# A change to a kernel

A Trainium2 kernel in Tile for eight cores. Each change is traced through the code before it is run; then its result is given, and at the end why.

## The inputs

From the reference program:

~~~python
kernel_name = 'mk_seq_preln_d1_jaxref_r8_008e20'
~~~

The reference program's inputs, by name, type and shape, before any split over the cores:

~~~text
L0_attn_x: bfloat16 [32, 256, 128]
L0_attn_W_in: bfloat16 [512, 128]
L0_attn_conv_w: bfloat16 [256, 1, 4]
L0_attn_conv_b: bfloat16 [256]
L0_attn_W_gate: bfloat16 [96, 256]
L0_attn_W_delta: bfloat16 [256, 64]
L0_attn_delta_bias: bfloat16 [256]
L0_attn_A_log: bfloat16 [256, 16]
L0_attn_D: bfloat16 [256]
L0_attn_W_out: bfloat16 [128, 256]
L0_ffn_gate_w: bfloat16 [8, 128]
L0_ffn_w_gate: bfloat16 [8, 128, 176]
L0_ffn_w_up: bfloat16 [8, 128, 176]
L0_ffn_w_down: bfloat16 [8, 176, 128]
L0_ffn_sw_gate: bfloat16 [128, 352]
L0_ffn_sw_up: bfloat16 [128, 352]
L0_ffn_sw_down: bfloat16 [352, 128]
~~~

## The kernel

This version passes the check below.

~~~python
import numpy as np
import ml_dtypes
import concourse.bass as bass
from concourse import mybir
from concourse.kernels.custom_comms.mesh import tile_mesh_allgather_device
ALU = mybir.AluOpType
AF = mybir.ActivationFunctionType
BF = mybir.dt.bfloat16
F32 = mybir.dt.float32
AX = mybir.AxisListType.X
CORES = ("core_a", "core_b", "hbm")
GROUPS = [list(range(8))]
H2 = 2
NG = 2
S = 16
E = 8
FE = 176
NF = E * FE
NSH = 352
def input_shard_spec():
    return {"L0_attn_x": (CORES, None, None)}
def kernel(tc, ins, outs):
    nc = tc.nc
    out = outs[0][:, :, :]
    V, G, A, PE, SP = nc.vector, nc.gpsimd, nc.scalar, nc.tensor, nc.sync
    I = {k[3:]: v[(slice(None),) * len(v.shape)] for k, v in ins.items()}
    x_d = I["attn_x"]
    cst = np.zeros((128, 192), np.float32)
    cst[:, :128] = np.eye(128)
    cst[:, 128:] = np.tile(np.eye(64), (2, 1))
    cst_d = nc.inline_tensor(cst.astype(ml_dtypes.bfloat16), name="cst")
    with (
        tc.tile_pool(name="w", bufs=1) as wp,
        tc.tile_pool(name="act", bufs=1) as ap,
        tc.tile_pool(name="rot", bufs=2) as rp,
        tc.tile_pool(name="dr", bufs=1, space=bass.MemoryType.DRAM) as dp,
        tc.tile_pool(name="psx", bufs=2, space=bass.MemoryType.PSUM) as px,
        tc.tile_pool(name="psm", bufs=3, space=bass.MemoryType.PSUM) as pm,
        tc.tile_pool(name="psy", bufs=1, space=bass.MemoryType.PSUM) as py,
    ):
        def mm_bank(name, dt=F32, cols=512):
            return pm.tile([128, cols], dt, name=name, tag="mm")
        xt = [wp.tile([128, 4, 128], BF, name=f"x{g}") for g in range(NG)]
        xgd = x_d.rearrange("n (t b) d -> (n t) (b d)", b=4)
        cs = wp.tile([128, 192], BF, name="cs")
        ident = cs[:, :128]
        win = wp.tile([128, 4, 128], BF, name="win")
        cw = wp.tile([128, 2, 4], BF, name="cw")
        wg_ = wp.tile([96, 256], BF, name="wgate")
        wd_ = wp.tile([128, 2, 64], BF, name="wdelta")
        cols = wp.tile([128, 3, 2], BF, name="cols")
        alog = wp.tile([128, 2, S], BF, name="alog")
        wo_ = wp.tile([128, 256], BF, name="wout")
        gw_ = wp.tile([8, 128], BF, name="gw")
        SP.dma_start(out=xt[0][:].rearrange("p b d -> p (b d)"), in_=xgd[:128])
        A.dma_start(out=cs[:], in_=cst_d[:, :])
        SP.dma_start(out=win[:], in_=I["attn_W_in"].rearrange("(a p) d -> p a d", p=128))
        A.dma_start(out=cw[:], in_=I["attn_conv_w"].rearrange("(a p) o k -> p a (o k)", p=128))
        SP.dma_start(out=alog[:], in_=I["attn_A_log"].rearrange("(a p) s -> p a s", p=128))
        SP.dma_start(out=xt[1][:].rearrange("p b d -> p (b d)"), in_=xgd[128:])
        SP.dma_start(out=wg_[:], in_=I["attn_W_gate"])
        SP.dma_start(out=wd_[:], in_=I["attn_W_delta"].rearrange("(a p) r -> p a r", p=128))
        SP.dma_start(out=gw_[:], in_=I["ffn_gate_w"])
        SP.dma_start(out=wo_[:], in_=I["attn_W_out"])
        for i, nm_ in enumerate(("attn_conv_b", "attn_delta_bias", "attn_D")):
            G.dma_start(out=cols[:, i], in_=I[nm_].rearrange("(a p) -> p a", p=128))
        xr = wp.tile([128, 4, 2, 128], BF, name="xr")
        wg = wp.tile([128, 14 * 128], BF, name="wg")
        wu = wp.tile([128, 14 * 128], BF, name="wu")
        wdn = wp.tile([128, 14, 128], BF, name="wdn")
        def load_late():
            SP.dma_start(out=xr[:].rearrange("p n c d -> p n (c d)"), in_=x_d.rearrange("n (t c) d -> t n (c d)", c=2))
            SP.dma_start(out=wu[:, :NF].rearrange("d (e f) -> d e f", e=E),
                         in_=I["ffn_w_up"].rearrange("e d f -> d e f"))
            SP.dma_start(out=wu[:, NF:NF + NSH], in_=I["ffn_sw_up"])
            for j in range(11):
                for e, z in segs[j]:
                    if z is not None:
                        lo = max(128 * j, e * FE)
                        hi = min(128 * j + 128, (e + 1) * FE)
                        SP.dma_start(out=wuz[:, z, lo - 128 * j:hi - 128 * j],
                                     in_=I["ffn_w_up"][e, :, lo - e * FE:hi - e * FE])
            SP.dma_start(out=wg[:, :NF].rearrange("d (e f) -> d e f", e=E),
                         in_=I["ffn_w_gate"].rearrange("e d f -> d e f"))
            SP.dma_start(out=wg[:, NF:NF + NSH], in_=I["ffn_sw_gate"])
            SP.dma_start(out=wdn[:, :11, :], in_=I["ffn_w_down"].rearrange("e f d -> (e f) d")
                         .rearrange("(j p) d -> p j d", p=128))
            SP.dma_start(out=wdn[:, 11:13, :], in_=I["ffn_sw_down"][:256].rearrange("(j p) d -> p j d", p=128))
            SP.dma_start(out=wdn[:96, 13, :], in_=I["ffn_sw_down"][256:])
        xnT = [ap.tile([128, 2, 259], BF, name=f"xnT{g}") for g in range(NG)]
        u = [ap.tile([128, 2, 2, 256], BF, name=f"u{g}") for g in range(NG)]
        so = [ap.tile([128, 2, 2, 256], BF, name=f"so{g}") for g in range(NG)]
        dl = [ap.tile([128, 2, 2, 256], BF, name=f"dl{g}") for g in range(NG)]
        du = [ap.tile([128, 2, 2, 256], BF, name=f"du{g}") for g in range(NG)]
        duT = [ap.tile([128, 4, 2, 128], BF, name=f"duT{g}") for g in range(NG)]
        dgb = [ap.tile([128, 4, S, 64], BF, name=f"dgb{g}") for g in range(NG)]
        cbc = [ap.tile([128, 2, S, 256], BF, name=f"cbc{g}") for g in range(NG)]
        yg = [ap.tile([128, 2, 256], BF, name=f"yg{n}") for n in range(4)]
        NFB = 20
        fb = [ap.tile([128, 2, 2, 256], BF, name=f"fb{i}") for i in range(NFB)]
        bT = [ap.tile([128, 4, S], BF, name=f"bT{g}") for g in range(NG)]
        npow = wp.tile([128, 4], F32, name="npow")
        colf = wp.tile([128, 3, 2], F32, name="colf")
        wint = wp.tile([128, 4, 256], BF, name="wint")
        wot = wp.tile([128, 2, 128], BF, name="wot")
        wbc = wp.tile([128, 2, 32], BF, name="wbc")
        wz = wp.tile([128, 2, 256], BF, name="wz")
        nega = wp.tile([128, 2, S], F32, name="nega")
        ddiag = wp.tile([128, 2, 128], BF, name="ddiag")
        def ln_stats(src, nb):
            st = rp.tile([128, nb, 6], F32, name="st")
            mv = rp.tile([128, nb, 2], F32, name="mv")
            for b in range(nb):
                V.bn_stats(out=st[:, b, :], in_=src[:, b, :])
            for b in range(nb):
                V.bn_aggr(out=mv[:, b, :], in_=st[:, b, :])
            ve = rp.tile([128, nb], F32, name="ve")
            V.tensor_scalar(out=ve[:], in0=mv[:, :, 1], scalar1=1e-5, scalar2=None, op0=ALU.add)
            rs = rp.tile([128, nb], F32, name="rs")
            G.tensor_tensor(out=rs[:], in0=ve[:], in1=npow[:, :nb], op=ALU.pow)
            return mv, rs
        def normalise(dst, src, mv, rs, nb, eng):
            if eng is A:
                nm = rp.tile([128, nb], F32, name="nm")
                V.scalar_tensor_tensor(out=nm[:], in0=mv[:, :, 0], scalar=-1.0, in1=rs[:], op0=ALU.mult, op1=ALU.mult)
            for b in range(nb):
                if eng is A:
                    A.activation(dst[:, b, :], src[:, b, :], AF.Identity, scale=rs[:, b:b + 1], bias=nm[:, b:b + 1])
                else:
                    V.tensor_scalar(out=dst[:, b, :], in0=src[:, b, :], scalar1=mv[:, b, 0:1], scalar2=rs[:, b:b + 1],
                                    op0=ALU.subtract, op1=ALU.mult)
        wout = wp.tile([128, 2, 128], BF, name="woutT")
        gwc = wp.tile([128, 2, 8], BF, name="gwc")
        wog = wp.tile([128, 2, 2, 8], BF, name="wog")
        xrT = wp.tile([128, 4, 2, 128], BF, name="xrT")
        segs = []
        nsplit = 0
        for j in range(11):
            e0 = (128 * j) // FE
            e1 = (128 * j + 127) // FE
            if e0 == e1:
                segs.append([(e0, None)])
            else:
                segs.append([(e0, nsplit), (e1, nsplit + 1)])
                nsplit += 2
        wuz = wp.tile([128, nsplit, 128], BF, name="wuz")
        gh = wp.tile([8, 2, 128], BF, name="gh")
        def prep_router_rows():
            gs = wp.tile([8, 1], F32, name="gs")
            V.tensor_reduce(out=gs[:], in_=gw_[:], axis=AX, op=ALU.add)
            V.tensor_scalar(out=gs[:], in0=gs[:], scalar1=1.0 / 128, scalar2=None, op0=ALU.mult)
            gf = wp.tile([8, 128], F32, name="gf")
            V.tensor_scalar(out=gf[:], in0=gw_[:], scalar1=gs[:], scalar2=None, op0=ALU.subtract)
            V.tensor_copy(out=gh[:, 0, :], in_=gf[:])
            V.tensor_tensor(out=gh[:, 1, :], in0=gf[:], in1=gh[:, 0, :], op=ALU.subtract)
        def prep_router_T():
            pt = bank("pd", "pt1", BF)
            for i in range(2):
                PE.transpose(pt[:, 256 + 8 * i:264 + 8 * i], gh[:, i, :], ident[:8, :8])
            for a in range(2):
                PE.transpose(pt[:, a * 128:(a + 1) * 128], wo_[:, a * 128:(a + 1) * 128], ident)
            return pt
        def prep_router_evac(pt):
            V.tensor_copy(out=gwc[:], in_=pt[:, 256:272].rearrange("p (i e) -> p i e", i=2))
            V.tensor_copy(out=wout[:], in_=pt[:, :256].rearrange("p (a h) -> p a h", a=2))
        def prep_router():
            prep_router_rows()
            yield
            ptr = prep_router_T()
            yield
            prep_router_evac(ptr)
        def prep_late():
            pw = mm_bank("pw")
            for a in range(2):
                for i in range(2):
                    PE.matmul(pw[:, a * 8:a * 8 + 8], wo_[:, a * 128:(a + 1) * 128], gwc[:, i, :], start=(i == 0), stop=(i == 1))
            yield
            for a in range(2):
                V.tensor_copy(out=wog[:, a, 0, :], in_=pw[:, a * 8:a * 8 + 8])
            for a in range(2):
                V.tensor_tensor(out=wog[:, a, 1, :], in0=pw[:, a * 8:a * 8 + 8], in1=wog[:, a, 0, :], op=ALU.subtract)
            for n in range(4):
                px_ = mm_bank("pxr", BF, 1024)
                for c in range(2):
                    PE.transpose(px_[:, c * 128:(c + 1) * 128], xr[:, n, c, :], ident)
                A.copy(xrT[:, n].rearrange("p c t -> p (c t)"), px_[:, :256])
                yield
        def spread_b(eng, g, s0, s1, bs=range(4)):
            n = s1 - s0
            for b in bs:
                eng.tensor_tensor(out=dgb[g][:, b, s0:s1],
                                  in0=cs[:, 128:].unsqueeze(1).broadcast_to([128, n, 64]),
                                  in1=bT[g][:, b, s0:s1].unsqueeze(2).broadcast_to([128, n, 64]), op=ALU.mult)
        def quarter(t, b):
            return t.rearrange("p q (t b) -> p b (q t)", b=4)[:, b, :]
        zero = wp.tile([128, 512], BF, name="zero")
        def bank(tag, name, dt=F32):
            pool, bufs = {"mm": (pm, 3), "x": (px, 2), "y": (py, 2), "pd": (py, 1)}[tag]
            return pool.tile([128, 512 if dt is F32 else 1024], dt, name=name, tag=tag, bufs=bufs)
        def input_stage():
            V.memset(zero[:], 0.0)
            V.memset(npow[:], -0.5)
            wps = bank("pd", "warm")
            def warm(n):
                for _ in range(n):
                    PE.matmul(wps[:], zero[:, :128], zero[:], start=True, stop=True)
            warm(9)
            G.memset(xnT[0][:, :, 0:3], 0.0)
            G.memset(xnT[1][:, :, 0:3], 0.0)
            for i in range(8):
                G.memset(fb[i][:, :, :, 0:1], 0.0)
            G.memset(wg[:, NF + NSH:], 0.0)
            G.memset(wu[:, NF + NSH:], 0.0)
            G.memset(wdn[96:, 13, :], 0.0)
            A.activation(nega[:], alog[:], AF.Exp)
            dmy = rp.tile([128, 1], F32, name="dmy")
            A.activation(dmy[:], zero[:, 0:1], AF.Silu)
            cwf = rp.tile([128, 2, 4], F32, name="cwf")
            dg = []
            for a in range(2):
                d_ = rp.tile([128, 4, 128], BF, name="dgk")
                dg.append(d_)
            def wint_diag(a):
                for k in range(4):
                    V.tensor_scalar(out=dg[a][:, k, :], in0=ident, scalar1=cwf[:, a, k:k + 1], scalar2=None, op0=ALU.mult)
            def wint_mm(a):
                ps = bank("mm", "ps_wint")
                PE.matmul(ps[:], win[:, a, :], dg[a][:].rearrange("p k h -> p (k h)"), start=True, stop=True)
                return ps[:].rearrange("p (k h) -> p k h", k=4)
            tp = bank("y", "tpx", BF)
            def to_hidden(g, xn):
                o = tp[:, 512 * g:512 * g + 512]
                for b in range(4):
                    PE.transpose(o[:, b * 128:(b + 1) * 128], xn[:, b, :], ident)
                (A.copy if g == 0 else V.tensor_copy)(xnT[g][:, :, 3:].rearrange("p q (t b) -> p q b t", b=4),
                                                      o.rearrange("p (b q t) -> p q b t", b=4, q=2))
            mv0, rs0 = ln_stats(xt[0], 4)
            V.tensor_copy(out=cwf[:], in_=cw[:])
            wint_diag(0)
            G.tensor_copy(out=colf[:], in_=cols[:])
            G.tensor_scalar(out=nega[:], in0=nega[:], scalar1=-1.0, scalar2=0.0, op0=ALU.mult, op1=ALU.add)
            pt2 = bank("y", "pt2", BF)
            for a in range(2):
                PE.transpose(pt2[:, 512 + a * 128:512 + (a + 1) * 128], win[:, 2 + a, :], ident)
            pw0 = wint_mm(0)
            A.copy(wint[:, :, 0:128], pw0)
            warm(2)
            xn0 = rp.tile([128, 4, 128], BF, name="xn", bufs=1)
            normalise(xn0, xt[0], mv0, rs0, 4, V)
            to_hidden(0, xn0)
            wint_diag(1)
            pw1 = wint_mm(1)
            A.copy(wint[:, :, 128:256], pw1)
            for a in range(2):
                PE.transpose(pt2[:64, a * 128:(a + 1) * 128], wd_[:, a, :], ident)
            for a in range(2):
                PE.transpose(pt2[:, 256 + a * 96:256 + a * 96 + 96], wg_[:, a * 128:(a + 1) * 128], ident[:96, :96])
            wdt = wp.tile([64, 256], BF, name="wdt")
            A.copy(wdt[:], pt2[:64, :256])
            mv1, rs1 = ln_stats(xt[1], 4)
            G.memset(wuz[:], 0.0)
            for i in range(8, NFB):
                G.memset(fb[i][:, :, :, 0:1], 0.0)
            conv(0, 0, "x")
            conv_act(0, 0)
            V.tensor_copy(out=wot[:], in_=pt2[:, 512:768].rearrange("p (a h) -> p a h", a=2))
            V.tensor_copy(out=wbc[:], in_=pt2[:, 256:448].rearrange("p (a h) -> p a h", a=2)[:, :, 64:96])
            psd = bank("mm", "psd")
            for a in range(2):
                PE.matmul(psd[:, a * 256:(a + 1) * 256], wg_[:64, a * 128:(a + 1) * 128], wdt[:], start=True, stop=True)
            V.tensor_copy(out=wz[:], in_=psd[:].rearrange("p (a h) -> p a h", a=2))
            conv(0, 1, "x")
            conv_act(0, 1)
            xn1 = rp.tile([128, 4, 128], BF, name="xn", bufs=1)
            normalise(xn1, xt[1], mv1, rs1, 4, V)
            to_hidden(1, xn1)
            warm(2)
            for a in range(2):
                V.tensor_scalar(out=ddiag[:, a, :], in0=ident, scalar1=colf[:, 2, a:a + 1], scalar2=None, op0=ALU.mult)
            delta(0, "x")
            pb, pc = bc_mm(0)
            conv(1, 0, "mm")
            conv(1, 1, "mm")
            bc_evac(0, pb, pc)
            spread_b(V, 0, 0, 2)
            spread_b(G, 0, 4, 8)
            softplus(0)
            delta_u(0, 0)
            spread_b(V, 0, 2, 4)
            transpose_du(0, 0, "pd")
            spread_b(G, 0, 8, 10)
            load_late()
        pus = {}
        def conv(g, a, tag):
            pu = bank(tag, "pu")
            for k in range(4):
                PE.matmul(pu[:], wint[:, k, a * 128:(a + 1) * 128], xnT[g][:, :, k:k + 256],
                          start=(k == 0), stop=(k == 3))
            pus[g, a] = pu
        def conv_act(g, a):
            A.activation(u[g][:, a].rearrange("p q t -> p (q t)"), pus.pop((g, a))[:], AF.Silu, bias=colf[:, 0, a:a + 1])
        pzs = {}
        def delta(g, tag, ms=(0, 1)):
            for m in ms:
                pz = bank(tag, "pz")
                for a in range(2):
                    PE.matmul(pz[:], wz[:, a, m * 128:(m + 1) * 128], u[g][:, a].rearrange("p q t -> p (q t)"),
                              start=(a == 0), stop=(a == 1))
                pzs[g, m] = pz
        def delta_u(g, m):
            V.tensor_tensor(out=du[g][:, m], in0=dl[g][:, m], in1=u[g][:, m], op=ALU.mult)
        def softplus(g, ms=(0, 1)):
            for m in ms:
                A.activation(dl[g][:, m].rearrange("p q t -> p (q t)"), pzs[g, m][:], AF.Softplus, bias=colf[:, 1, m:m + 1])
        def bc_mm(g):
            pc = bank("mm", "pc")
            for a in range(2):
                PE.matmul(pc[:S, :], wbc[:, a, 16:32], u[g][:, a].rearrange("p q t -> p (q t)"), start=(a == 0), stop=(a == 1))
            pb = bank("mm", "pb")
            for b in range(4):
                for a in range(2):
                    PE.matmul(pb[:, b * S:(b + 1) * S], quarter(u[g][:, a], b), wbc[:, a, :16],
                              start=(a == 0), stop=(a == 1))
            return pb, pc
        def bc_evac(g, pb, pc):
            csb = rp.tile([S, 2, 256], BF, name="csb")
            V.tensor_copy(out=csb[:], in_=pc[:S, :].rearrange("p (q t) -> p q t", q=2))
            V.tensor_copy(out=bT[g][:], in_=pb[:, :64].rearrange("p (b s) -> p b s", b=4))
            cdr = dp.tile([2, S, 256], BF, name=f"cdr{g}")
            SP.dma_start(out=cdr[:, :, :].rearrange("q s t -> s q t"), in_=csb[:])
            for i in range(4):
                for q in range(2):
                    SP.dma_start(out=cbc[g][:, q, 4 * i:4 * i + 4],
                                 in_=cdr[q, 4 * i:4 * i + 4].unsqueeze(0).broadcast_to([128, 4, 256]))
        def outgate(g, tags=("mm", "mm")):
            for a in range(2):
                po = bank(tags[a], "po")
                PE.matmul(po[:], wot[:, a, :], xnT[g][:, :, 3:], start=True, stop=True)
                A.activation(so[g][:, a].rearrange("p q t -> p (q t)"), po[:], AF.Silu)
        def transpose_du(g, a, tag):
            td = bank(tag, "td", BF)
            for b in range(4):
                PE.transpose(td[:, b * 128:(b + 1) * 128], quarter(du[g][:, a], b), ident)
            V.tensor_copy(out=duT[g][:, :, a, :], in_=td[:, :512].rearrange("p (b h) -> p b h", b=4))
        def first_group():
            yield
            delta_u(0, 1)
            yield
            transpose_du(0, 1, "pd")
            yield
            for s0 in (10, 12, 14):
                spread_b(G, 0, s0, s0 + 2)
                yield
                yield
            yield from prep_router()
        def second_group():
            conv_act(1, 0)
            conv_act(1, 1)
            outgate(0, ("mm", "pd"))
            yield
            yield
            yield
            pb, pc = bc_mm(1)
            yield
            bc_evac(1, pb, pc)
            outgate(1)
            yield
            for m in range(2):
                delta(1, "mm", (m,))
                yield
            softplus(1)
            hold[0] = False
            todo = [(V, s0, b0) for s0 in (0, 2) for b0 in (0, 2)] + [(G, s0, b0) for s0 in range(4, 16, 2) for b0 in (0, 2)]
            def piece(i):
                e, s0, b0 = todo[i]
                spread_b(e, 1, s0, s0 + 2, (b0, b0 + 1))
            for i in (4, 5, 6):
                piece(i)
                yield
            for m in range(2):
                delta_u(1, m)
            piece(7)
            yield
            for a in range(2):
                transpose_du(1, a, "mm")
                piece(8 + a)
                yield
            late = prep_late()
            for i in (0, 1, 2, 3, 10, 11, 12, 13, 14, 15):
                piece(i)
                next(late, None)
                yield
            for _ in late:
                yield
        hold = [False]
        fs = {}
        def exps(g):
            for a in range(2):
                for sp in range(8):
                    i = a * 8 + sp
                    f = fb[(16 * g + i) % NFB]
                    for s in range(2):
                        A.activation(f[:, :, s, 1:], dl[g][:, a, :, 1:], AF.Exp,
                                     scale=nega[:, a, 2 * sp + s:2 * sp + s + 1])
                        fs[g, a, sp] = f
                        yield
        chunks = [(n, a, sp) for a in range(2) for sp in range(8) for n in range(2)]
        chunks += [(n, a, sp) for n in (2, 3) for a in range(2) for sp in range(8)]
        K = len(chunks)
        xbs, chs, yps = {}, {}, {}
        def emit_x(k):
            n, a, sp = chunks[k]
            g, q = divmod(n, 2)
            xb = px.tile([128, 2, 256], F32, name="xb", tag="x")
            for b in range(4):
                PE.matmul(xb[:].rearrange("p s (t b) -> p s b t", b=4)[:, :, b, :], duT[g][64 * q:64 * q + 64, b, a, :],
                          dgb[g][64 * q:64 * q + 64, b, 2 * sp:2 * sp + 2, :], start=True, stop=True)
            xbs[k] = xb
        def emit_scan(k):
            n, a, sp = chunks[k]
            g, q = divmod(n, 2)
            hs = rp.tile([128, 2, 256], BF, name="hs", bufs=5)
            V.tensor_tensor_scan(out=hs[:].rearrange("p s t -> p (s t)"),
                                 data0=fs[g, a, sp][:, q].rearrange("p s t -> p (s t)"),
                                 data1=xbs.pop(k)[:].rearrange("p s t -> p (s t)"),
                                 initial=0.0, op0=ALU.mult, op1=ALU.add)
            ch = rp.tile([128, 2, 256], BF, name="ch", bufs=5)
            (V if k >= K - 2 or (k < 32 and k % 5 == 2) else G).tensor_tensor(out=ch[:], in0=hs[:], in1=cbc[g][:, q, 2 * sp:2 * sp + 2], op=ALU.mult)
            chs[k] = ch
        def emit_y(k):
            n, a, sp = chunks[k]
            g, q = divmod(n, 2)
            if sp == 0:
                yps[n, a] = py.tile([128, 256], F32, name="yp", tag="y", bufs=2)
                PE.matmul(yps[n, a][:], ddiag[:, a, :], u[g][:, a, q, :], start=True, stop=False)
            ch = chs.pop(k)
            for s in range(2):
                PE.matmul(yps[n, a][:], ident, ch[:, s, :], start=False, stop=(sp == 7 and s == 1))
        def emit_yg(k):
            n, a, sp = chunks[k]
            if sp == 7:
                g, q = divmod(n, 2)
                V.tensor_tensor(out=yg[n][:, a], in0=yps.pop((n, a))[:], in1=so[g][:, a, q], op=ALU.mult)
        def stage_c(n, fast):
            ygc = yg[n][:].rearrange("p a (t c) -> p a c t", c=2)
            def project(dst, close, part=(0, 1, 2)):
                for i in part:
                    for c in range(2):
                        if i == 0:
                            PE.matmul(dst[:, c, :], ident, xr[:, n, c, :], start=(c == 0), stop=False)
                        else:
                            PE.matmul(dst[:, c, :], ygc[:, i - 1, c, :], wout[:, i - 1, :], start=False,
                                      stop=(close and c == 1 and i == 2))
            def logits(dst, part=(0, 1, 2)):
                for k in part:
                    for c in range(2):
                        for i in range(2):
                            lhs, rhs = (xrT[:, n, c, :], gwc[:, i, :]) if k == 0 else (ygc[:, k - 1, c, :], wog[:, k - 1, i, :])
                            PE.matmul(dst[:, c * 8:c * 8 + 8], lhs, rhs, start=(k == 0 and c == 0 and i == 0),
                                      stop=(k == 2 and c == 1 and i == 1))
            pp = mm_bank("p1")
            p1 = pp[:, :256].rearrange("p (b d) -> p b d", b=2)
            pl = mm_bank("pl")[:, :16]
            if fast:
                project(p1, True, (0, 1))
                logits(pl, (0, 1))
                yield
                project(p1, True, (2,))
                logits(pl, (2,))
            else:
                project(p1, True)
                logits(pl)
            plv = pl.rearrange("p (b e) -> p b e", b=2)
            if fast:
                x1, lr = p1, plv
            else:
                x1 = rp.tile([128, 2, 128], F32, name="x1")
                lr = rp.tile([128, 2, 8], F32, name="lr")
                A.copy(x1[:], p1)
                A.copy(lr[:], plv)
                yield
            yield
            mv, rs = ln_stats(x1, 2)
            mx = rp.tile([128, 2, 8], F32, name="mx")
            for b in range(2):
                V.max(out=mx[:, b, :], in_=lr[:, b, :])
            mk = rp.tile([128, 2, 8], F32, name="mk")
            V.tensor_tensor(out=mk[:], in0=lr[:], in1=mx[:, :, 1:2].broadcast_to([128, 2, 8]), op=ALU.is_ge)
            yield
            if n < 2:
                yield
            ls = rp.tile([128, 2, 8], F32, name="ls")
            for b in range(2):
                V.tensor_scalar(out=ls[:, b, :], in0=lr[:, b, :], scalar1=mx[:, b, 0:1], scalar2=rs[:, b:b + 1],
                                op0=ALU.subtract, op1=ALU.mult)
            th = rp.tile([128, 2, 8], F32, name="th")
            A.activation(th[:], ls[:], AF.Tanh, scale=0.5)
            xn = rp.tile([128, 2, 128], BF, name="xn2")
            normalise(xn, x1, mv, rs, 2, V if fast else A)
            yield
            tp = mm_bank("tp2", BF, 1024)
            for b in range(2):
                PE.transpose(tp[:, b * 128:(b + 1) * 128], xn[:, b, :], ident)
            xT = rp.tile([128, 256], BF, name="xT")
            if not fast:
                A.copy(xT[:], tp[:, :256])
            om = rp.tile([128, 2, 8], F32, name="om")
            V.tensor_scalar(out=om[:], in0=th[:], scalar1=-1.0, scalar2=1.0, op0=ALU.mult, op1=ALU.add)
            V.reciprocal(out=om[:], in_=om[:])
            if fast:
                V.tensor_copy(out=xT[:], in_=tp[:, :256])
            ee = rp.tile([128, 2, 2, 8], F32, name="ee")
            V.scalar_tensor_tensor(out=ee[:, 1], in0=om[:], scalar=-0.5, in1=mk[:], op0=ALU.add, op1=ALU.mult)
            V.tensor_scalar(out=ee[:, 0], in0=om[:], scalar1=-0.5, scalar2=None, op0=ALU.add)
            if not fast:
                yield
            zz = rp.tile([128, 2, 2], F32, name="zz")
            V.tensor_reduce(out=zz[:], in_=ee[:], axis=AX, op=ALU.add)
            den = rp.tile([128, 2], F32, name="den")
            V.scalar_tensor_tensor(out=den[:], in0=zz[:, 0, :], scalar=1e-20, in1=zz[:, 1, :], op0=ALU.mult, op1=ALU.add)
            rd = rp.tile([128, 2], F32, name="rd")
            V.reciprocal(out=rd[:], in_=den[:])
            cm = rp.tile([128, 2, 8], BF, name="cm")
            V.scalar_tensor_tensor(out=cm[:], in0=ee[:, 1], scalar=2.5, in1=rd[:].unsqueeze(2).broadcast_to([128, 2, 8]),
                                   op0=ALU.mult, op1=ALU.mult)
            yield
            sgs, ups = {}, {}
            xc = rp.tile([128, 8, 256], BF, name="xc", bufs=2)
            hT = rp.tile([128, 14, 256], BF, name="hT")
            pds = []
            def start_down():
                pds.append(bank("pd", "pd")[:, :256].rearrange("p (c d) -> p c d", c=2))
                project(pds[0], False)
            def gate(jp):
                pg = mm_bank("pg")
                for i in range(2):
                    j = 2 * jp + i
                    PE.matmul(pg[:, i * 256:(i + 1) * 256], wg[:, j * 128:(j + 1) * 128], xT[:], start=True, stop=True)
                sg = rp.tile([128, 512], BF, name="sg", bufs=7)
                A.activation(sg[:], pg[:], AF.Silu)
                sgs[jp] = sg
            def up(jp, evac, tag="mm"):
                pu = bank(tag, "pup")
                for i in range(2):
                    j = 2 * jp + i
                    o = pu[:, i * 256:(i + 1) * 256]
                    if j >= 11:
                        PE.matmul(o, wu[:, j * 128:(j + 1) * 128], xT[:], start=True, stop=True)
                    else:
                        for z_, (e, z) in enumerate(segs[j]):
                            w = wu[:, j * 128:(j + 1) * 128] if z is None else wuz[:, z, :]
                            PE.matmul(o, w, xc[:, e, :], start=(z_ == 0), stop=(z_ == len(segs[j]) - 1))
                if evac:
                    us = rp.tile([128, 512], BF, name="us", bufs=3)
                    A.copy(us[:], pu[:])
                    pu = us
                ups[jp] = pu
            def glu(jp):
                V.tensor_tensor(out=hT[:, 2 * jp:2 * jp + 2, :].rearrange("p j t -> p (j t)"), in0=sgs.pop(jp)[:], in1=ups.pop(jp)[:], op=ALU.mult)
            def down(c, jps):
                for jp in jps:
                    for j in (2 * jp, 2 * jp + 1):
                        PE.matmul(pds[0][:, c, :], hT[:, j, c * 128:(c + 1) * 128], wdn[:, j, :], start=False,
                                  stop=(j == 11 and c == 1))
            if fast:
                gate(6)
                gate(0)
                up(6, False, "x")
                start_down()
                glu(6)
                def comb(e, tag):
                    pcb = bank(tag, "pcb")
                    for i in range(2):
                        for c in range(2):
                            PE.matmul(pcb[:, (2 * i + c) * 128:(2 * i + c + 1) * 128],
                                      cm[:, c, e + i:e + i + 1].broadcast_to([128, 128]), ident, start=True, stop=True)
                    V.tensor_tensor(out=xc[:, e:e + 2, :], in0=xT[:].unsqueeze(1).broadcast_to([128, 2, 256]),
                                    in1=pcb[:].rearrange("p (e t) -> p e t", e=2), op=ALU.mult)
                def down2(jp):
                    for c in range(2):
                        down(c, (jp,))
                comb(0, "x")
                comb(2, "y")
                gate(1)
                up(0, False, "x")
                glu(0)
                comb(4, "y")
                gate(2)
                up(1, False, "y")
                glu(1)
                comb(6, "x")
                gate(3)
                up(2, False, "y")
                glu(2)
                gate(4)
                down2(6)
                up(3, True, "x")
                gate(5)
                up(4, False, "x")
                up(5, True, "y")
                glu(4)
                glu(3)
                glu(5)
                for jp in (0, 1, 2, 4, 3, 5):
                    down2(jp)
            else:
                tcm = mm_bank("tcm", BF, 1024)
                for c in range(2):
                    PE.transpose(tcm[:8, c * 128:(c + 1) * 128], cm[:, c, :], ident)
                cmT = rp.tile([8, 256], BF, name="cmT")
                A.copy(cmT[:], tcm[:8, :256])
                cmd = dp.tile([8, 256], BF, name=f"cmd{n}")
                SP.dma_start(out=cmd[:], in_=cmT[:])
                cmb = rp.tile([128, 8, 256], BF, name="cmb", bufs=1)
                SP.dma_start(out=cmb[:], in_=cmd[:, :].unsqueeze(0).broadcast_to([128, 8, 256]))
                gate(6)
                gate(0)
                yield
                up(6, True)
                gate(1)
                gate(2)
                yield
                glu(6)
                gate(3)
                yield
                gate(4)
                gate(5)
                for e in (3, 4, 5, 6, 7):
                    G.tensor_tensor(out=xc[:, e:e + 1], in0=xT[:].unsqueeze(1), in1=cmb[:, e:e + 1], op=ALU.mult)
                for e0, e1 in ((0, 3),):
                    V.tensor_tensor(out=xc[:, e0:e1], in0=xT[:].unsqueeze(1).broadcast_to([128, e1 - e0, 256]),
                                    in1=cmb[:, e0:e1], op=ALU.mult)
                yield
                up(0, True)
                up(1, True)
                yield
                for jp in (2, 4):
                    up(jp, True)
                    up(jp + 1, True)
                    glu(jp - 2)
                    glu(jp - 1)
                    yield
                start_down()
                glu(4)
                glu(5)
                for c in range(2):
                    down(c, (6, 0))
                yield
                for c in range(2):
                    down(c, (1, 2, 3))
                yield
                for c in range(2):
                    down(c, (4, 5))
            res = rp.tile([128, 2, 128], BF, name="res")
            A.copy(res[:], pds[0])
            every = rp.tile([128, 8, 256], BF, name="every", bufs=1)
            tile_mesh_allgather_device(tc, every[:], res[:].rearrange("p c d -> p (c d)"), "R p f -> S p R f",
                                       replica_groups=GROUPS)
            SP.dma_start(out=out.rearrange("(r n) (t c) d -> n t r (c d)", n=4, c=2)[n], in_=every[:])
        def run(gen):
            for _ in gen:
                pass
        ET = mybir.EngineType
        with tc.manual_schedule(engines={ET.DVE, ET.Activation, ET.PE, ET.Pool}):
            input_stage()
            ex0, ex1 = exps(0), exps(1)
            def step(gen, n):
                for _ in range(n):
                    next(gen, None)
            step(ex0, 4)
            emit_x(0)
            BURST = 6
            side = []
            starts = {0: [first_group()], BURST: [second_group()], 34: [stage_c(0, False)], 38: [stage_c(1, False)], 51: [stage_c(2, False)]}
            LAG = 3
            for k in range(K):
                if k + 1 < K:
                    emit_x(k + 1)
                if k == BURST:
                    hold[0] = True
                if not hold[0]:
                    for _ in range(2):
                        if next(ex0, True) is True:
                            next(ex1, None)
                if k < K:
                    emit_scan(k)
                if k >= LAG:
                    emit_y(k - LAG)
                if k >= LAG + 1:
                    emit_yg(k - LAG - 1)
                side += starts.get(k, [])
                for gen in list(side):
                    try:
                        next(gen)
                    except StopIteration:
                        side.remove(gen)
            last = stage_c(3, True)
            for k in range(K - LAG, K):
                if k == K - 1:
                    next(last)
                emit_y(k)
            emit_yg(K - 1)
            while next(last, True) is None:
                for gen in side:
                    next(gen, None)
            for gen in side:
                run(gen)
~~~

## The check

Each version is built for the chip and then run in the instruction-level simulator with its race detector on. The run must end, and the outputs must be finite and agree with the reference within bounds. A version can fail by a data race, a semaphore race, a deadlock, NaN or inf, wrong values, a read of memory that it has not written, or a refusal by the build. The simulator fills memory that was never written with NaN and refuses most reads of bytes that still belong to an earlier tile. Tile gives a tile its slot at its first write; tiles of one tag take their slots in the order in which the code first writes them, while other ready work may be reordered; a deadlock over slots is found when the kernel is built.

## Change 1, to the kernel above

~~~diff
--- before.py
+++ after.py
@@ -279,15 +279,14 @@
                 V.tensor_scalar(out=ddiag[:, a, :], in0=ident, scalar1=colf[:, 2, a:a + 1], scalar2=None, op0=ALU.mult)
             delta(0, "x")
             pb, pc = bc_mm(0)
+            softplus(0)
+            delta_u(0, 0)
+            transpose_du(0, 0, "pd", evac=False)
             conv(1, 0, "mm")
-            conv(1, 1, "mm")
             bc_evac(0, pb, pc)
             spread_b(V, 0, 0, 2)
+            transpose_evac(0, 0)
             spread_b(G, 0, 4, 8)
-            softplus(0)
-            delta_u(0, 0)
-            spread_b(V, 0, 2, 4)
-            transpose_du(0, 0, "pd")
             spread_b(G, 0, 8, 10)
             load_late()
         pus = {}
@@ -337,12 +336,20 @@
                 po = bank(tags[a], "po")
                 PE.matmul(po[:], wot[:, a, :], xnT[g][:, :, 3:], start=True, stop=True)
                 A.activation(so[g][:, a].rearrange("p q t -> p (q t)"), po[:], AF.Silu)
-        def transpose_du(g, a, tag):
+        tds = {}
+        def transpose_du(g, a, tag, evac=True):
             td = bank(tag, "td", BF)
             for b in range(4):
                 PE.transpose(td[:, b * 128:(b + 1) * 128], quarter(du[g][:, a], b), ident)
+            tds[g, a] = td
+            if evac:
+                transpose_evac(g, a)
+        def transpose_evac(g, a):
+            td = tds.pop((g, a))
             V.tensor_copy(out=duT[g][:, :, a, :], in_=td[:, :512].rearrange("p (b h) -> p b h", b=4))
         def first_group():
+            conv(1, 1, "mm")
+            spread_b(V, 0, 2, 4)
             yield
             delta_u(0, 1)
             yield
@@ -363,13 +370,12 @@
             pb, pc = bc_mm(1)
             yield
             bc_evac(1, pb, pc)
-            outgate(1)
-            yield
-            for m in range(2):
-                delta(1, "mm", (m,))
-                yield
+            delta(1, "mm", (0,))
+            yield
+            delta(1, "mm", (1,))
             softplus(1)
             hold[0] = False
+            yield
             todo = [(V, s0, b0) for s0 in (0, 2) for b0 in (0, 2)] + [(G, s0, b0) for s0 in range(4, 16, 2) for b0 in (0, 2)]
             def piece(i):
                 e, s0, b0 = todo[i]
@@ -489,6 +495,8 @@
             yield
             if n < 2:
                 yield
+            if n == 0:
+                outgate(1)
             ls = rp.tile([128, 2, 8], F32, name="ls")
             for b in range(2):
                 V.tensor_scalar(out=ls[:, b, :], in0=lr[:, b, :], scalar1=mx[:, b, 0:1], scalar2=rs[:, b:b + 1],
@@ -618,13 +626,12 @@
                 yield
                 up(6, True)
                 gate(1)
+                yield
+                glu(6)
                 gate(2)
                 yield
-                glu(6)
+                yield
                 gate(3)
-                yield
-                gate(4)
-                gate(5)
                 for e in (3, 4, 5, 6, 7):
                     G.tensor_tensor(out=xc[:, e:e + 1], in0=xT[:].unsqueeze(1), in1=cmb[:, e:e + 1], op=ALU.mult)
                 for e0, e1 in ((0, 3),):
@@ -633,12 +640,15 @@
                 yield
                 up(0, True)
                 up(1, True)
+                gate(4)
                 yield
                 for jp in (2, 4):
                     up(jp, True)
                     up(jp + 1, True)
                     glu(jp - 2)
                     glu(jp - 1)
+                    if jp == 2:
+                        gate(5)
                     yield
                 start_down()
                 glu(4)
~~~

### Trace

1. The hunks, in order.
 - `input_stage`: `softplus(0)`, `delta_u(0, 0)` and `transpose_du(..., evac=False)` move ahead of `conv(1, 0, "mm")`. `conv(1, 1, "mm")` and `spread_b(V, 0, 2, 4)` leave. `transpose_evac(0, 0)` follows the first V spread. Tags "pd" and "mm"; buffers dl, du, duT, dgb.
 - `transpose_du` is split by the dict `tds`, and `first_group` opens with the two removed calls.
 - `second_group`: `outgate(1)` leaves, the two `delta` calls sit closer together, and `softplus(1)` and `hold[0] = False` come earlier.
 - `stage_c`: `outgate(1)` runs for n == 0 before `ls` (two "mm" banks, so[1]).
 - `stage_c`, slow path: gates 2 to 5 and glu(6) move, with one more yield (tags sg 7, us 3, mm 3).

2. Input stage, names and order. `tds` is bound before `input_stage()` is called, so the closures resolve. PSUM slots: "pd" 1, "x" 2, "y" 2, "mm" 3. "pd" holds `warm`; its last writer is `warm(2)`, ahead of `delta(0, "x")`. Then td is written into "pd". PE's transposes wait for V's `delta_u(0, 0)`, which waits for A's `softplus(0)`, which waits for PE's `delta(0, "x")`, earlier on PE. On V, `delta_u` precedes `bc_evac`, and nothing before it needs a later PE instruction. No cycle.

3. "mm" in that stage: wint0, wint1, psd, pc, pb, then pu(1,0). psd's slot is freed by the wz copy, earlier on V. So pc, pb and pu(1,0) fill the three slots, and `bc_evac` frees two. At k=0, `conv(1, 1, "mm")` takes one. pu(1,0) and pu(1,1) stay live until `conv_act` at k=6, and one slot remains; `first_group` in between uses only "pd". At k=6 both `conv_act` calls precede `outgate(0, ("mm", "pd"))`. The "pd" tile of `transpose_du(0, 1)` was evacuated at k=2.

4. Is dgb[0] columns 2..3 written before it is read? Chunks 0 and 1 use sp=0; chunk 2 uses sp=1. `emit_x(1)` is issued at k=0 and `emit_x(2)` at the head of k=1. The side list runs at the end of k=0, so `spread_b(V, 0, 2, 4)` comes first. duT[0] for a=0 is written by `transpose_evac(0, 0)` before `emit_x(0)`. Later `first_group` segments keep their k, because the first segment still ends at the first yield.

5. `second_group`: k=6 conv_act and outgate(0); k=9 bc_mm(1); k=10 bc_evac(1) and delta m=0; k=11 delta m=1, softplus(1), hold false. pz0 takes the third "mm" slot, and pz1 one that `bc_evac` freed. pzs[1,0] exists before `softplus(1)`.

6. Does the earlier release of `hold` let an exp overwrite an fb still needed? Before k=6, 4+12 steps give sp 0..7 of a=0. Stepping resumes at k=12, so a=1 is made at k=12..19, one sp per trip; chunk 16 first needs a=1 sp=0 at k=16, and it exists at k=12. ex1 makes entry i at k=20+i into fb[(16+i)%20]. For i=4 that is fb[0], whose last scan was k=1. For i=15 it is fb[11], last scanned at k=23, while the write is at k=35. Chunk 32+i reads entry i at k=32+i, after k=20+i. dl[1] is written at k=11. All ordered correctly.

7. Pieces of dgb[1] now run k=12..27; `emit_x(32)` is at k=31. `transpose_du(1, a, "mm")` at k=16 and 17 pops its own entry at once. `prep_late` runs k=18..22, after gwc at k=11.

8. so[1], the riskiest moved write. First read: `emit_yg` for chunk 39 (n=2, a=0, sp=7), at k=43. `stage_c(0)` starts at k=34: projection k=34, empty k=35, stats k=36, the `if n < 2: yield` at k=37, `outgate(1)` at k=38. Five trips to spare. xnT[1] and wot are not rewritten. In "mm", pp and pl were copied out by A at k=34. The two po tiles are read by A at once, and `stage_c(1)`'s pp and pl follow in the same trip behind them.

9. Slow path segments for n<2, relative to the start: 7 gate6, gate0; 8 up6, gate1; 9 glu6, gate2; 10 empty; 11 gate3, xc; 12 up0, up1, gate4; 13 up2, up3, glu0, glu1, gate5; 14 up4, up5, glu2, glu3; 15 start_down, glu4, glu5; 16; 17 res. Every gate comes before its glu: gate5 in 13, glu5 in 15; gate4 in 12, glu4 in 15.

10. sg slots with stages 0 and 1 overlapping. By k=45 the tiles are s0: 6,0,1,2,3 and s1: 6,0, which is seven, with s0's 6 freed at k=43. At k=46 s0 gate4 takes that slot, then s1 gate1 needs one that only s0's glu(0) at k=47 frees. Does A wait for ever there? V's glu(0) needs sg0 and us0, both produced on A before that Silu. Ahead of it on V stands scan 47, whose xb comes from `emit_x(47)`, at the head of k=46 on PE. Its hs slot needs chunk 42's multiply on G, which needs nothing past the blocked Silu. So V reaches glu(0) and A resumes. It stalls but closes.

11. us slots (3): at k=46 us0, us1 and s1's us6. At k=47 us2 waits for glu0 and us3 for glu1, both needing only earlier copies. gate5 is placed after those glus: s0 2,3,4,5 plus s1 0,1,2 make seven once s1's glu6 frees its tile, before s1's gate2. At k=48 us4 takes s1's us6 slot and us5 waits for glu2, whose us2 copy is earlier on A.

12. cmb has one buffer. s0 reads it at k=45 and s1's cmb is created at k=45; s0 is earlier in `side`, so its reads precede the overwrite in code order. "pd": s0 holds it k=49..51, s1 k=53..55.

13. Does the extra yield break the tail? n=2 has 17 segments. k=51..63 runs 13, through up2/up3/gate5. `last` yields None four times inside the while, so four more side steps run: up4/up5, start_down, down(1,2,3), then down(4,5) with `A.copy(res[:], pds[0])`. The fifth `next(last)` holds the fast `start_down` on the single "pd" slot. Stage 2's reader is issued just before it, so the order is right with no step spare. Another segment would have put PE's write ahead of the release.

14. "mm" in the tail: `last` keeps pp and pl, leaving one slot. up4 and up5 pass through it in turn. us5 waits for glu2 on V, which stands behind `emit_yg(63)`, whose PE work is earlier. tp2 then takes the slot, and gate(6) comes after V has read p1 and plv.

15. Weighing. No new operand changes engine or memory kind, and no allocation grows. The tightest spots are "pd" in step 13 and the sg wait in step 10; both close. The riskiest new access is `outgate(1)` writing so[1], closed by `emit_yg` at k=43 against k=38. The forecast is a pass, with the remaining risk on a slot deadlock.

Verdict before the run: it passes the check (chance of passing: 88 in 100).

### Result

The version passed the check.

## Why change 1 passed

A near version deadlocked:

~~~text
concourse.bass_interp.DeadlockException: Deadlock detected!
Tile sg_1382 (needed by I-1383, InstActivation from kernel.py::548) is waiting for a slot of tag 'sg' (without tag= or offset=, a tile's tag is its name) of pool 'rot' (bufs=7); all of that tag's slots are held by sg_1248, sg_1269, sg_1274, sg_1304, sg_1350, sg_1355, sg_1377.
Tile pup_1407 (needed by I-1408, InstMatmult from kernel.py::556) is waiting for a slot of tag 'mm' of pool 'psm' (bufs=3); all of that tag's slots are held by pg_1379, pup_1395, pup_1401.
If the tiles on a line above must be live at the same time, raise bufs= for their tag or give some of them another tag.
[cut]
~~~

From that version to this one:

~~~diff
--- before.py
+++ after.py
@@ -627,12 +627,10 @@
                 up(6, True)
                 gate(1)
+                yield
+                glu(6)
                 gate(2)
                 yield
-                glu(6)
+                yield
                 gate(3)
-                yield
-                yield
-                gate(4)
-                gate(5)
                 for e in (3, 4, 5, 6, 7):
                     G.tensor_tensor(out=xc[:, e:e + 1], in0=xT[:].unsqueeze(1), in1=cmb[:, e:e + 1], op=ALU.mult)
@@ -643,4 +641,5 @@
                 up(0, True)
                 up(1, True)
+                gate(4)
                 yield
                 for jp in (2, 4):
@@ -649,4 +648,6 @@
                     glu(jp - 2)
                     glu(jp - 1)
+                    if jp == 2:
+                        gate(5)
                     yield
                 start_down()
~~~

The riskiest place is tag `sg` with 7 slots, when `stage_c(0)` and `stage_c(1)` overlap. Only a glu frees an `sg`, and `glu(0)` needs the Activation copy made by `up(0, True)`.

Here, by k=46, stage 0 holds gates 0 to 4 and stage 1 holds 6 and 0: seven. The next request, stage 1's `gate(1)`, would be an eighth live tile and must wait for stage 0's `glu(0)`. In that trip Activation has already been given the copies of `up(0, True)` and `up(1, True)`. `glu(0)` at k=47 therefore has its operands, and Activation resumes. Placing `gate(4)` after those `up` lines, with `gate(5)` after `glu(1)`, keeps this right.

The near version issued `gate(4)` and `gate(5)` at k=45, a trip before `up(0, True)`. Stage 0 then held gates 0 to 5 and stage 1's `gate(6)` took the seventh slot. The blocked `sg_1382` is likely stage 1's `gate(0)`. The copies of `pup_1395` and `pup_1401`, likely stage 0's `up(0, True)` and `up(1, True)`, stand behind it on Activation, so `glu(0)` can never run; `pup_1407` waits for 'mm'.

The unchanged kernel had one fewer yield before `up(0, True)`, so the copies came ahead in k=45. The rule comes from the code and the message.

On a chip. No chip run of this version is shown, and a pass in the simulator leaves that open.

The trace in hindsight. The forecast was right. Step 10 decided it: it counted seven `sg` tiles by k=45, found that stage 1's `gate(1)` must wait for `glu(0)`, and showed that sg0 and us0 are both produced earlier on Activation. The near run's message shows the cycle that this order avoids. Only one remark is inexact: step 1 says that the two `delta` calls sit closer together, but one yield separates them both before and after, and each merely comes one trip earlier. The pass settles the slot doubts of steps 10, 11, 13 and 14. Step 13's remark that another segment would put PE's write ahead of the release is not run.

To carry over. When moving rotating-tile producers between segments of interleaved generators, find the first request beyond `bufs` and check that everything its releasing reader needs is already issued ahead of that request on the engine that would block.
